# A change to a kernel

A Trainium2 kernel in raw Bass. Each change is traced through the code before it is run; then its result is given, and at the end why.

## The inputs

From the reference program:

~~~python
kernel_name = 'mk_decoder_postln_d1_seqx_r8_180b69'
~~~

The reference program's inputs, by name, type and shape:

~~~text
x: float32 [4, 256, 256]
ctx_2048: float32 [4, 256, 256]
L0_attn_W_K: float32 [16, 128, 256]
L0_attn_W_Q: float32 [16, 128, 256]
L0_attn_W_V: float32 [16, 128, 256]
L0_attn_W_O: float32 [256, 2048]
L0_xattn_q_w: float32 [256, 256]
L0_xattn_q_b: float32 [256]
L0_xattn_k_w: float32 [256, 256]
L0_xattn_k_b: float32 [256]
L0_xattn_v_w: float32 [256, 256]
L0_xattn_v_b: float32 [256]
L0_xattn_k_img_w: float32 [256, 256]
L0_xattn_k_img_b: float32 [256]
L0_xattn_v_img_w: float32 [256, 256]
L0_xattn_v_img_b: float32 [256]
L0_xattn_o_w: float32 [256, 256]
L0_xattn_o_b: float32 [256]
L0_xattn_norm_q_w: float32 [256]
L0_xattn_norm_k_w: float32 [256]
L0_xattn_norm_k_img_w: float32 [256]
L0_ffn_gate_w: float32 [256, 8]
L0_ffn_gate_b: float32 [8]
L0_ffn_w1: float32 [8, 256, 1024]
L0_ffn_b1: float32 [8, 1024]
L0_ffn_w2: float32 [8, 1024, 256]
L0_ffn_b2: float32 [8, 256]
~~~

## The kernel

This version passes the check below. Parts that the changes do not touch are left out, as marked.

~~~python
import concourse.bass as bass
from concourse import mybir
from contextlib import ExitStack
def build_decoder_layer(nc, xT_d, x_d, w_attn_d, ctxT_d, w_x_d, qb_d, kb_d, vb_d, ob_d, nq_d, nk_d,
                        gate_w_d, gate_b_d, w1_d, b1_d, w2_d, b2_d, xs_d, ys_d, out_d):
    f32 = mybir.dt.float32
    f32r = mybir.dt.float32r
    bf16 = mybir.dt.bfloat16
    u32 = mybir.dt.uint32
    i32 = mybir.dt.int32
    ALU = mybir.AluOpType
    ACT = mybir.ActivationFunctionType
    AX = mybir.AxisListType
    P = 128
    D = 256
    DC = D // P
    B = x_d.shape[1] // 2
    TT = x_d.shape[1]
    N = TT * P
    S = N // B
    PAIRS = w_attn_d.shape[0]
    H = 2 * PAIRS
    DH = P
    STEPS = H * B
    XH = 16
    XD = D // XH
    ITEMS = XH * B
    E = w1_d.shape[0]
    F = w1_d.shape[3]
    FC = F // P
    SCALE = float(DH) ** -0.5
    XSCALE = float(XD) ** -0.5
    MASKED = 1e10 * SCALE
    LN_EPS = 1e-5
    RMS_EPS = 1e-6
    PART = 512
# ... lines 37 to 40 left out
    EARLY = 2
    ctx = ExitStack()
    with ctx:
# ... lines 44 to 68 left out
        ctxT = sb(ctx, "ctxT", [P, DC, N])
        w_x = sb(ctx, "w_x", [P, 4, DC, D])
        rows_bc = sb(ctx, "rows_bc", [P, 5, D])
        vb_col = sb(ctx, "vb_col", [P, DC])
        w1 = [sb(ctx, f"w1_{i}", [P, DC, F]) for i in range(2)]
        w2 = [sb(ctx, f"w2_{i}", [P, FC, D]) for i in range(2)]
        b1 = sb(ctx, "b1", [P, E, FC])
        gate_w = sb(ctx, "gate_w", [P, DC, E])
# ... lines 77 to 89 left out
        before = sb(ctx, "before", [P, P], bf16)
# ... lines 91 to 106 left out
        xT_raw = sb(s1, "xT_raw", [P, DC, N])
        xT_hi = sb(s1, "xT_hi", [P, DC, N], f32r)
        xT_lo = sb(s1, "xT_lo", [P, DC, N], f32r)
        w_raw = sb(s1, "w_raw", [P, 4, PART])
        wqk_hi = [sb(s1, f"wqk_hi{i}", [P, PART], f32r) for i in range(2)]
        wqk_lo = [sb(s1, f"wqk_lo{i}", [P, PART], f32r) for i in range(2)]
        wv_hi = sb(s1, "wv_hi", [P, PART], f32r)
        wv_lo = sb(s1, "wv_lo", [P, PART], f32r)
# ... lines 115 to 118 left out
        V = sb(s1, "V", [P, TT, 2 * DH])
# ... lines 120 to 131 left out
        xT1 = sb(s2, "xT1", [P, DC, N])
# ... lines 133 to 137 left out
        xz = [sb(s2, f"xz{i}", [P, DC, S]) for i in range(2)]
# ... lines 139 to 163 left out
        xgT = sb(s3, "xgT", [P, DC, P])
        xg_s = sb(s3, "xg_s", [P, EARLY, D])
        w2_hi1 = sb(s3, "w2_hi1", [P, FC, D], f32r)
        w2_lo1 = sb(s3, "w2_lo1", [P, FC, D], f32r)
        ys = sb(s3, "ys", [P, D])
        w2_hi, w2_lo = (w2_hi0, w2_hi1), (w2_lo0, w2_lo1)
        s3.close()
        bank = [ctx.enter_context(nc.psum_tensor(f"bank{i}", [P, 512], f32)) for i in range(8)]
        ps_qk = bank[0:2]
        ps_s = bank[2:4]
        ps_t = bank[4]
        ps_v = bank[5]
        ps_o = bank[6]
        ps_z = bank[7]
        ps_stack = bank[0:2]
        ps_xt = bank[6:8]
        ps_pv = bank[4]
        ps_m = bank[4]
        ps_zt = bank[5]
# ... lines 183 to 190 stand in the diff
            x1_ready xt_done xt_evac
            xk_done xv_done k_ready k_ss v_ready q_done q_ready q_ss
            pool_step krs_ready stats_ready rstd_ready weights_ready ln_stats ln_rstd qrs_ready kst_ready qst_ready stk_done stk_evac_act stk_evac_dve const_ready padded v_ones
            xs_done xmax_ready xm_done xm_evac xm_in xst_done xexp_done xpv_done z_evac zt_done z_ready zb_done xz_evac
            xo_done xbias_ready xo_added ln_sums
            x2_ready x2t_done x2t_evac g_in g_done sub_ready gexp_done sel_ready rank_done slots_ready cum_ready
            xs_written xgs_in w_in0 w_in1 b2_in xg_in xgt_done xgt_ready h_done h_gelu h_hi_ready h_split w2_hi_ready w2_split y_done y_evac y_stored
            ylo_in yhi_in0 yhi_in1 yhi_in2 yhi_in3 yhi_in4 yhi_in5 yhi_in6 yhi_in7 var_ready root_ready factors_ready out_ready out_written""".split()
        s = {n: sem(n) for n in names}
        block = ctx.enter_context(nc.Block())
        def pairs_loop(eng, body):
            body(0, first_pair=True)
            with eng.Fori(1, PAIRS - 1) as p:
                body(p)
            body(PAIRS - 1, last_pair=True)
        ROUNDS = [(0, TT - 4), (TT - 4, TT - 2), (TT - 2, TT)]
        H_PARTS = (0, 3, 6)
# ... lines 208 to 216 left out
        def is_last(p):
            return isinstance(p, int) and p == PAIRS - 1
# ... lines 219 to 226 left out
        def z_needed(p, t):
            return 8 * p + (3, 4, 7, 8)[t // 2] if is_last(p) else 8 * p + 5 + t // 2
        def stack_parts(u, normed):
            k = u // 2 % 2
            parts = (stack_k, stack_q)[k][u % 2]
            if k == 1:
                hi = parts[:, :, 0:2 * XD].rearrange("p h (a d) -> p h a d", a=2)
                lo = parts[:, :, 2 * XD:3 * XD]
            else:
                hi = parts[:, :, :].rearrange("p h (a c d) -> p h a c d", a=2, c=2)[:, :, :, 0, :]
                lo = parts[:, :, XD:2 * XD]
            one = normed[:, :].rearrange("p (h d) -> p h d", h=XH)
            two = one.unsqueeze(2).to_broadcast([P, XH, 2, XD])
            return hi, lo, parts[:, :, 0:XD].bitcast(f32), one, two
        def head_rows(h):
            return slice(h % 2 * 4 * XD, (h % 2 + 1) * 4 * XD)
# ... lines 243 to 250 stand in the diff
            sp.dma_start(w_raw[:, 3, :], w_attn_d[0, :, 3, :]).then_inc(s["wo_in"], 16)
            sp.dma_start(acc[:, :, :], x_d).then_inc(s["acc_in"], 16)
            sp.wait_ge(s["wqk_split"], 1)
            sp.dma_start(w_raw[:, 0, :], w_attn_d[1, :, 0, :]).then_inc(s["wqk_in0"], 16)
            sp.wait_ge(s["wv_split"], 1)
            sp.dma_start(w_raw[:, 2, :], w_attn_d[1, :, 2, :]).then_inc(s["wv_in"], 16)
            sp.wait_ge(s["wqk_split"], 2)
            sp.dma_start(w_raw[:, 1, :], w_attn_d[1, :, 1, :]).then_inc(s["wqk_in1"], 16)
            sp.dma_start(ctxT[:, :, :], ctxT_d).then_inc(s["misc_in"], 16)
            sp.dma_start(w_x[:, :, :, :], w_x_d).then_inc(s["misc_in"], 16)
            sp.dma_start(vb_col[:, :], vb_d).then_inc(s["misc_in"], 16)
            for n, row in enumerate((qb_d, kb_d, ob_d, nq_d, nk_d)):
                sp.dma_start(rows_bc[:, n, :], row.partition_broadcast(P)).then_inc(s["misc_in"], 16)
            sp.dma_start(gate_w[:, :, :], gate_w_d).then_inc(s["g_in"], 16)
            sp.dma_start(gate_b[:, :], gate_b_d.partition_broadcast(P)).then_inc(s["g_in"], 16)
            sp.dma_start(b1[:, :, :], b1_d).then_inc(s["g_in"], 16)
            sp.wait_ge(s["x0_written"], 1)
            def next_parts(p):
                sp.wait_ge(s["wqk_split"], 2 * p + 3)
                sp.dma_start(w_raw[:, 0, :], w_attn_d[bass.ds(p + 2, 1), :, 0, :]).then_inc(s["wqk_in0"], 16)
                sp.wait_ge(s["wv_split"], p + 2)
                sp.dma_start(w_raw[:, 2, :], w_attn_d[bass.ds(p + 2, 1), :, 2, :]).then_inc(s["wv_in"], 16)
                sp.wait_ge(s["wo_split"], p + 1)
                sp.dma_start(w_raw[:, 3, :], w_attn_d[bass.ds(p + 1, 1), :, 3, :]).then_inc(s["wo_in"], 16)
                sp.dma_start(xs_d[bass.ds(p * N, N), :].rearrange("(a b) d -> a (b d)", a=P),
                             w1[0][:, :, :].rearrange("p c f -> p (c f)")).then_inc(s["slots_zeroed"], 16)
                sp.dma_start(ys_d[bass.ds((p + 1) * N, N), :].rearrange("(a b) d -> a (b d)", a=P),
                             w1[0][:, :, :].rearrange("p c f -> p (c f)")).then_inc(s["slots_zeroed"], 16)
                sp.wait_ge(s["wqk_split"], 2 * p + 4)
                sp.dma_start(w_raw[:, 1, :], w_attn_d[bass.ds(p + 2, 1), :, 1, :]).then_inc(s["wqk_in1"], 16)
# ... lines 281 to 283 left out
            sp.dma_start(w_raw[:, 3, :], w_attn_d[PAIRS - 1, :, 3, :]).then_inc(s["wo_in"], 16)
            for d, e in [(xs_d, e) for e in range(PAIRS - 2, E)] + [(ys_d, e) for e in range(PAIRS - 1, E)]:
                sp.dma_start(d[e * N:(e + 1) * N, :].rearrange("(a b) d -> a (b d)", a=P),
                             w1[0][:, :, :].rearrange("p c f -> p (c f)")).then_inc(s["slots_zeroed"], 16)
            sp.wait_ge(s["slots_zeroed"], 16 * (2 * E - 1))
# ... lines 289 to 309 left out
            lo = EARLY
            for e in range(E):
                skip = sp.value_load(first_i[0:1, e:e + 1], min_val=0, max_val=N // P - 1) if e < EARLY else 0
                hi = sp.value_load(cum_i[0:1, e:e + 1], min_val=EARLY + 1, max_val=EARLY + 3 * E)
                with sp.Fori(lo, hi) as i:
                    sp.wait_ge(s["xgt_done"], i + 1)
                    row = nc.s_assert_within((i - lo + skip) * P + e * CAP, e * CAP, (e + 1) * CAP - P,
                                             skip_runtime_bounds_check_because="an expert has at most CAP tokens")
                    sp.dma_start(xg[:, :], xs_d[bass.ds(row, P), :]).then_inc(s["xg_in"], 16)
                lo = hi
            sp.wait_ge(s["xgt_done"], lo + 1)
# ... lines 321 to 326 left out
        def _(pool):
# ... lines 328 to 333 left out
            g.memset(ident[:, :], 0.0).then_inc(s["zeroed"], 1)
            g.memset(mask[:, :], 0.0).then_inc(s["zeroed"], 1)
            g.memset(before[:, :], 0.0).then_inc(s["zeroed"], 1)
            pool.wait_ge(s["zeroed"], 3)
            g.affine_select(out=ident[:, :], in_=ident[:, :], compare_op=ALU.not_equal, fill=1.0,
                            base=0, pattern=[[-1, P]], channel_multiplier=1).then_inc(s["ident_ready"], 1)
            for at in (0, 256):
                g.affine_select(out=mask[:, at:at + P], in_=mask[:, at:at + P], compare_op=ALU.is_ge,
                                fill=MASKED, base=0, pattern=[[-1, P]],
                                channel_multiplier=1).then_inc(s["mask_ready"], 1)
            g.affine_select(out=before[:, :], in_=before[:, :], compare_op=ALU.is_ge, fill=1.0,
                            base=0, pattern=[[-1, P]], channel_multiplier=1).then_inc(s["ident_ready"], 1)
            g.memset(ones_bf[:, :], 1.0).then_inc(s["ident_ready"], 1)
            g.memset(sel[:, TT, :], 0.0).then_inc(s["ident_ready"], 1)
            g.memset(zeros_e[:, :], 0.0).then_inc(s["ident_ready"], 1)
            g.iota(iota_e[:, :], pattern=[[1, E]], base=0, channel_multiplier=0,
# ... lines 350 to 355 stand in the diff
            for i in range(2):
                g.memset(stack_k[i][:, :, 3 * XD:4 * XD].bitcast(f32), 0.0).then_inc(s["padded"], 1)
            pool.wait_ge(s["padded"], B + 2)
            for b in range(B):
                g.memset(Vd[b][:, :, :, XD:XD + 1], 1.0).then_inc(s["v_ones"], 1)
            for i in range(2):
                g.memset(stack_k[i][:, :, 3 * XD:3 * XD + 1].bitcast(f32), 1.0).then_inc(s["const_ready"], 1)
            pool.wait_ge(s["x0_written"], 1)
            g.dma_start(ys_d[0:N, :].rearrange("(a b) d -> a (b d)", a=P),
                        w1[0][:, :, :].rearrange("p c f -> p (c f)")).then_inc(s["y_stored"], 16)
            def split(part, hi, lo, hi_sem, hi_count, done):
                pool.nop(nofuse=True)
                g.tensor_copy(hi[:, :], w_raw[:, part, :]).then_inc(hi_sem, 1)
                pool.wait_ge(hi_sem, hi_count)
                g.tensor_tensor(lo[:, :], w_raw[:, part, :], hi[:, :].bitcast(f32), ALU.subtract).then_inc(done, 1)
            def split_wo(p, first_pair=False):
                pool.wait_ge(s["wo_in"], 16 * p + 16)
                if not first_pair:
                    pool.wait_ge(s["o_done"], TT * p)
                split(3, wo_hi, wo_lo, s["wo_hi_ready"], p + 1, s["wo_split"])
            def split_parts(p, first_pair=False, last_pair=False):
                if last_pair:
                    split_wo(p)
                    return
                pool.wait_ge(s["wqk_in0"], 16 * p + 32)
                pool.wait_ge(s["qk_done"], 8 * p + 4)
                split(0, wqk_hi[0], wqk_lo[0], s["wqk_hi_ready"], 2 * p + 1, s["wqk_split"])
                pool.wait_ge(s["wv_in"], 16 * p + 32)
                pool.wait_ge(s["v_done"], TT * p + TT)
                split(2, wv_hi, wv_lo, s["wv_hi_ready"], p + 1, s["wv_split"])
                split_wo(p, first_pair)
# ... lines 387 to 394 stand in the diff
                pool_steps[0] += 1
                ins.then_inc(s["pool_step"], 1)
                pool.wait_ge(s["pool_step"], pool_steps[0])
            def stack_make(u):
                b, k, j = u // 4, u // 2 % 2, u % 2
                t = 2 * b + j
                src, r = ((k_tok, krs), (q_tok, qrs))[k]
                done = s[("kst_ready", "qst_ready")[k]]
                stepped(g.tensor_scalar(kn[:, :], src[:, t, :], r[:, t:t + 1], None, ALU.mult))
                stepped(g.tensor_tensor(kn[:, :], kn[:, :], rows_bc[:, 4 - k, :], ALU.mult))
                if u >= 4:
                    pool.wait_ge(s["stk_done"], 2 * u - 6)
                elif u == 0:
                    pool.wait_ge(s["const_ready"], 4)
                hi, lo, first_hi, one, two = stack_parts(u, kn)
                stepped(g.tensor_copy(hi, two))
                g.tensor_tensor(lo, one, first_hi, ALU.subtract).then_inc(done, 1)
                pool.wait_ge(done, t + 1)
# ... lines 413 to 425 left out
            def scatter(r):
                t0, t1 = ROUNDS[r]
                if r == 0:
                    pool.wait_ge(s["slots_zeroed"], 16 * (2 * E - 1))
# ... lines 430 to 472 left out
            lo = EARLY
            for e in range(E):
                skip = pool.value_load(first_i[0:1, e:e + 1], min_val=0, max_val=N // P - 1) if e < EARLY else 0
                hi = pool.value_load(cum_i[0:1, e:e + 1], min_val=EARLY + 1, max_val=EARLY + 3 * E)
                if e == E - 1:
                    pool.wait_ge(s["y_stored"], lo * 16 + 16)
                    pool.nop(nofuse=True)
                    for t in range(TT):
                        g.indirect_dma_start(y_lo[:, t, :], None, ys_d,
                                             bass.IndirectOffsetOnAxis(ap=slot_i[:, t, 0:1], axis=0))\
                            .then_inc(s["ylo_in"], 16)
                with pool.Fori(lo, hi) as i:
                    pool.wait_ge(s["y_evac"], i + 2)
                    row = nc.s_assert_within((i - lo + skip) * P + e * CAP, e * CAP, (e + 1) * CAP - P,
                                             skip_runtime_bounds_check_because="an expert has at most CAP tokens")
                    g.dma_start(ys_d[bass.ds(row, P), :], ys[:, :]).then_inc(s["y_stored"], 16)
                lo = hi
            pool.wait_ge(s["y_stored"], lo * 16 + 16)
            pool.nop(nofuse=True)
            for t in range(TT):
                g.indirect_dma_start(y_hi[:, t, :], None, ys_d,
# ... lines 494 to 499 stand in the diff
            return ps_s[t % 2][:, 0:D] if t < 4 else ps_v[:, t % 2 * D:t % 2 * D + D]
        def q_bank(b):
            return ps_t if b < 2 else ps_v
        def stack_reads(n):
            batch, m = n // 8, n % 8
            return (6 * batch + (m + 1 if m < 4 else 5 + (m - 4) // 2), 2 * batch + (0 if m < 5 else (m - 3) // 2))
        def on_act(n):
            return n % 8 < 4 or n % 2 == 0
        @block.tensor
        def _(pe):
            mm = nc.tensor.matmul
            def three(out, lh, ll, rh, rl, start, stop):
                mm(out, lh, rh, start=start, stop=False)
                mm(out, lh, rl, start=False, stop=False)
                return mm(out, ll, rh, start=False, stop=stop)
            def qk_unit(p, hh, u, fill=False):
                n = 8 * p + 4 * hh + u
                if u == 0:
                    pe.wait_ge(s["wqk_split"], 2 * p + hh + 1)
                if not (fill and u < 2):
# ... lines 520 to 536 stand in the diff
            def scores(p, st, first_pair):
                hh, b = head_of(p, st)
                pe.wait_ge(s["qk_evac"], 8 * p + 4 * hh + 2 * (b // 2) + 2)
                if not (first_pair and st < 2):
                    pe.wait_ge(s["s_masked"], 8 * p + st - 1)
                ps, q_, k_ = ps_s[st % 2], QT[hh], KT[hh]
                at = b * S
                mm(ps[:, 0:P], q_[:, at:at + P], k_[:, at:at + P], start=True, stop=True)
                mm(ps[:, P:P + S], q_[:, at + P:at + S], k_[:, at:at + S], start=True, stop=True)\
                    .then_inc(s["s_done"], 1)
            def transposes(i, buf, fill=False):
                pe.wait_ge(s["p_norm"], i + 1)
                if not fill:
                    pe.wait_ge(s["pt_evac"], i)
                for k in range(3):
                    last = nc.tensor.transpose(ps_t[:, k * P:(k + 1) * P], Pr[buf][:, k * P:(k + 1) * P], ident[:, :])
                last.then_inc(s["pt_done"], 1)
            def pv(p, st, fill=False):
                hh, b = head_of(p, st)
                i = 8 * p + st
                pe.wait_ge(s["v_evac"], TT * p + 2 * b + 2)
                pe.wait_ge(s["pt_evac"], i + 1)
                if not fill:
                    pe.wait_ge(s["zlo_ready"], i)
                mm(ps_z[:, 0:S], V[:, 2 * b, hh * DH:(hh + 1) * DH], PT[st % 2][:, 0:S], start=True, stop=False)
                mm(ps_z[:, P:S], V[:, 2 * b + 1, hh * DH:(hh + 1) * DH], PT[st % 2][:, S:S + P],
                   start=False, stop=True).then_inc(s["pv_done"], 1)
            def o_unit(p, t, fill=False):
# ... lines 565 to 572 left out
                elif not fill:
                    pe.wait_ge(s["o_added"], TT * p + t)
                for hh in range(2):
                    last = three(ps[:, 0:D], z_hi[:, hh, t * P:(t + 1) * P], z_lo[:, hh, t * P:(t + 1) * P],
                                 wo_hi[:, hh * D:(hh + 1) * D], wo_lo[:, hh * D:(hh + 1) * D], hh == 0, hh == 1)
                last.then_inc(s["o_done"], 1)
            def xk_unit(t):
                pe.wait_ge(s["misc_in"], 16 * 8)
                pe.wait_ge(s["v_evac"], TT * PAIRS)
                if t >= 1:
                    pe.wait_ge(s["k_ready"], t)
                for c in range(DC):
                    last = mm(ps_v[:, 0:D], ctxT[:, c, t * P:(t + 1) * P], w_x[:, 1, c, :],
                              start=c == 0, stop=c == DC - 1)
                last.then_inc(s["xk_done"], 1)
            def xv_unit(t):
# ... lines 589 to 591 left out
                for c in range(DC):
                    last = mm(ps_qk[t % 2][:, 0:D], ctxT[:, c, t * P:(t + 1) * P], w_x[:, 2, c, :],
                              start=c == 0, stop=c == DC - 1)
                last.then_inc(s["xv_done"], 1)
            def attend(p, first_pair=False, last_pair=False):
                for st in range(8):
# ... lines 598 to 602 left out
                    if v_tiles:
                        v_unit(*v_tiles[0])
# ... lines 605 to 607 left out
                    if o_tiles:
                        o_unit(*o_tiles[0], fill=first_pair and st == 7)
                    if started:
                        transposes(8 * p + st - 1, (st - 1) % 2, fill=first_pair and st == 1)
                    if st < 4:
                        qk_unit(p, 1, st)
                    elif not last_pair:
                        qk_unit(p + 1, 0, st - 4)
                    else:
                        xv_unit(2 * (st - 4))
                        xv_unit(2 * (st - 4) + 1)
                    if v_tiles:
                        v_unit(*v_tiles[1])
                    if last_pair and 2 <= st < 6:
                        xk_unit(2 * (st - 2) + 1)
                    if o_tiles:
# ... lines 624 to 637 stand in the diff
            def stack_half(n):
                u, q = n // 2, n % 2
                pe.wait_ge(s[("kst_ready", "qst_ready")[u // 2 % 2]], u // 4 * 2 + u % 2 + 1)
                if n < 2:
                    pe.wait_ge(s["v_ready"], TT)
                else:
                    pe.wait_ge(s["stk_evac_act"], stack_reads(n - 2)[0])
                    if n > 6:
                        pe.wait_ge(s["stk_evac_dve"], stack_reads(n - 2)[1])
                for hp in range(4 * q, 4 * q + 4):
                    last = nc.tensor.transpose(ps_stack[q][:, (hp % 4) * P:(hp % 4 + 1) * P],
                                               (stack_k, stack_q)[u // 2 % 2][u % 2][:, 2 * hp:2 * hp + 2, :]
                                               .rearrange("p a n -> p (a n)").bitcast(f32), ident[:, :])
                last.then_inc(s["stk_done"], 1)
            def xt_unit(t):
                pe.wait_ge(s["x1_ready"], t + 1)
                if t % 4 >= 2:
                    pe.wait_ge(s["xt_evac"], t - 1 if t < 4 else 6)
                for c in range(DC):
# ... lines 657 to 659 left out
            def q_tile(b, j):
# ... lines 661 to 665 left out
                for c in range(DC):
                    last = mm(q_bank(b)[:, j * D:(j + 1) * D], xT1[:, c, t * P:(t + 1) * P], w_x[:, 0, c, :],
                              start=c == 0, stop=c == DC - 1)
# ... lines 669 to 736 left out
            def xo_unit(t):
# ... lines 738 to 746 left out
                for c in range(DC):
                    last = mm(ps_stack[t % 2][:, 0:D], xz[b % 2][:, c, (t % 2) * P:(t % 2 + 1) * P], w_x[:, 3, c, :],
                              start=c == 0, stop=c == DC - 1)
                last.then_inc(s["xo_done"], 1)
            def x2t_unit(v):
# ... lines 752 to 754 left out
                for t in (2 * v, 2 * v + 1):
                    for c in range(DC):
                        at = (t % 2 * DC + c) * P
                        last = nc.tensor.transpose(ps_stack[v % 2][:, at:at + P], acc[:, t, c * P:(c + 1) * P], ident[:, :])
                last.then_inc(s["x2t_done"], 1)
            def gate_unit(r):
# ... lines 761 to 765 left out
                for t in range(t0, t1):
                    for c in range(DC):
                        last = mm(gate_bank(r)[:, t * E * E:(t + 1) * E * E].rearrange("p (a e) -> p a e", e=E),
                                  xT1[:, c, t * P:(t + 1) * P], gate_w[:, c, :].unsqueeze(1).to_broadcast([P, E, E]),
                                  start=c == 0, stop=c == DC - 1)
# ... lines 771 to 783 left out
            def xg_transposes(i):
                if isinstance(i, int) and i < EARLY:
# ... lines 786 to 790 left out
                for c in range(DC):
                    last = nc.tensor.transpose(bank[4][:, c * P:(c + 1) * P], src[:, c * P:(c + 1) * P], ident[:, :])
                last.then_inc(s["xgt_done"], 1)
            def h_products(e, i, a, z):
# ... lines 795 to 797 left out
                for f in range(a, z):
                    pe.wait_ge(s["h_gelu"], i * FC + f + FC - 3)
                    for c in range(DC):
                        last = mm(ps_h[f % 4][:, 0:P], w1[e % 2][:, c, f * P:(f + 1) * P], xgT[:, c, :],
                                  start=c == 0, stop=c == DC - 1)
                    last.then_inc(s["h_done"], 1)
            def y_products(e, i):
# ... lines 805 to 807 left out
                for f in range(FC):
                    if f in H_PARTS:
                        pe.wait_ge(s["h_split"], i * NP + NP + 1 + H_PARTS.index(f))
                    last = three(bank[5][:, 0:D], hT_hi[:, f, :], hT_lo[:, f, :], w2_hi[e % 2][:, f, :],
# ... lines 812 to 885 left out
            y_products(0, 0)
            for e in range(1, EARLY):
                ffn_tile(e, e)
            pe.wait_ge(s["cum_ready"], 1)
            lo = EARLY
            for e in range(E):
                hi = pe.value_load(cum_i[0:1, e:e + 1], min_val=EARLY + 1, max_val=EARLY + 3 * E)
                with pe.Fori(lo, hi) as i:
                    ffn_tile(e, i)
                lo = hi
        @block.scalar
        def _(act):
            A = nc.scalar.activation
            def qk_evac(p, hh, u):
                act.wait_ge(s["qk_done"], 8 * p + 4 * hh + u + 1)
                dst = (QT if u % 2 == 0 else KT)[hh][:, u // 2 * 512:u // 2 * 512 + 512]
# ... lines 902 to 908 stand in the diff
                A(z_hi[:, hh, b * S:(b + 1) * S], ps_z[:, 0:S], ACT.Copy).then_inc(s["zhi_ready"], 1)
            def exps(p, st, first_pair):
                buf = st % 2
                act.wait_ge(s["s_masked"], 8 * p + st + 1)
                if not (first_pair and st < 2):
                    act.wait_ge(s["pt_done"], 8 * p + st - 1)
                A(Pr[buf][:, 0:P], Sm[buf][:, 0:P], ACT.Exp, bias=nmax[buf][:, 0:1], scale=-1.0,
                  accum_out=rsum[buf][:, 0:1])
                A(Pr[buf][:, P:384], Sm[buf][:, P:384], ACT.Exp, bias=nmax[buf][:, 1:2], scale=-1.0,
                  accum_out=rsum[buf][:, 1:2]).then_inc(s["exp_done"], 1)
            def k_squares(t):
                act.wait_ge(s["k_ready"], t + 1)
                if t >= 1:
                    act.wait_ge(s["k_ss"], t)
                A(junk[:, :], k_tok[:, t, :], ACT.Square, accum_out=kss[:, t:t + 1]).then_inc(s["k_ss"], 1)
            def xv_evac(t):
# ... lines 925 to 927 left out
                A(Vd[t // 2][:, t % 2, :, 0:XD], ps_qk[t % 2][:, 0:D].rearrange("p (h d) -> p h d", h=XH), ACT.Copy)\
                    .then_inc(s["v_ready"], 1)
            def evacuate(p, first_pair=False, last_pair=False):
                for st in range(8):
                    v_tiles = [(p, 4 + 2 * st), (p, 5 + 2 * st)] if st < 2 else \
                        [(p + 1, 2 * (st - 6)), (p + 1, 2 * (st - 6) + 1)] if st >= 6 and not last_pair else []
                    if st >= 2 or not first_pair:
                        z_high(*((p, st - 2) if st >= 2 else (p - 1, st + 6)))
                    if v_tiles:
                        v_evac(*v_tiles[0])
                    if last_pair and 3 <= st < 7:
                        k_squares(2 * (st - 3))
                        k_squares(2 * (st - 3) + 1)
                    exps(p, st, first_pair)
                    if st < 4:
                        qk_evac(p, 1, st)
                    elif not last_pair:
                        qk_evac(p + 1, 0, st - 4)
                    else:
                        xv_evac(2 * (st - 4))
# ... lines 948 to 953 stand in the diff
                v_evac(0, t)
            pairs_loop(act, evacuate)
            z_high(PAIRS - 1, 6)
            def stack_read(n):
                b, k, j, q = n // 8, n // 4 % 2, n // 2 % 2, n % 2
                cols = slice(j * P, (j + 1) * P)
                if not on_act(n):
                    return
                act.wait_ge(s["stk_done"], n + 1)
                A((XK, QS)[k][b % 3][:, 4 * q:4 * q + 4, cols], ps_stack[q][:, :].rearrange("p (a n) -> p a n", a=4),
                  ACT.Copy).then_inc(s["stk_evac_act"], 1)
            def q_squares(t):
                act.wait_ge(s["q_ready"], t // 2 + 1)
                if t >= 1:
                    act.wait_ge(s["q_ss"], t)
                else:
# ... lines 970 to 972 left out
                A(junk[:, :], q_tok[:, t, :], ACT.Square, accum_out=qss[:, t:t + 1]).then_inc(s["q_ss"], 1)
            def q_root(a, z):
                act.wait_ge(s["q_ss"], z)
                A(qrs[:, a:z], qss[:, a:z], ACT.Sqrt, scale=1.0 / D / XSCALE ** 2, bias=eps_q[:, 0:1])\
                    .then_inc(s["root_ready"], 1)
            def xt_evac(t):
                act.wait_ge(s["xt_done"], t + 1)
                A(xT1[:, :, t * P:(t + 1) * P], xt_bank(t).rearrange("p (c n) -> p c n", c=DC),
                  ACT.Copy).then_inc(s["xt_evac"], 1)
            def xt_evac_two(t):
                act.wait_ge(s["xt_done"], t + 2)
                A(xT1[:, :, t * P:(t + 2) * P].rearrange("p c (t n) -> p t c n", t=2),
                  ps_v[:, :].rearrange("p (t c n) -> p t c n", t=2, c=DC), ACT.Copy).then_inc(s["xt_evac"], 2)
            def m_evac(u):
# ... lines 987 to 989 left out
                A(xnmT[u % 2][0:8, :], ps_m[0:8, S:S + P], ACT.Copy).then_inc(s["xm_evac"], 1)
            def x_exps(j):
# ... lines 992 to 994 left out
                A(xPT[j % 8][:, :, :], ps_xt[j % 2][:, :].rearrange("p (a n) -> p a n", a=2), ACT.Exp)\
                    .then_inc(s["xexp_done"], 1)
            def z_evac(g):
# ... lines 998 to 1000 left out
                A(zt[g % 2][:, :], ps_pv[:, 0:S], ACT.Copy).then_inc(s["z_evac"], 1)
            def xz_evac(u):
# ... lines 1003 to 1006 left out
                A(xz[b % 2][:, u % 2, :], ps_zt[:, 0:S], ACT.Identity, bias=vb_col[:, u % 2:u % 2 + 1])\
                    .then_inc(s["xz_evac"], 1)
            def x2t_evac(v):
                act.wait_ge(s["x2t_done"], v + 1)
                A(xT1[:, :, 2 * v * P:(2 * v + 2) * P].rearrange("p c (t n) -> p t c n", t=2),
                  ps_stack[v % 2][:, :].rearrange("p (t c n) -> p t c n", t=2, c=DC), ACT.Copy).then_inc(s["x2t_evac"], 1)
            def w2_high(e, a=0, z=FC):
                act.wait_ge(s[f"w_in{e % 2}"], 32 * (e // 2 + 1))
                for f in range(a, z, 2):
                    last = A(w2_hi[e % 2][:, f:f + 2, :], w2[e % 2][:, f:f + 2, :], ACT.Copy)
                if z == FC:
                    last.then_inc(s["w2_hi_ready"], 1)
            def gate_exp():
                act.wait_ge(s["sub_ready"], 1)
                A(probs[:, :, :], probs[:, :, :], ACT.Exp).then_inc(s["gexp_done"], 1)
            def late_sums():
                half = TT // 2
                act.wait_ge(s["o_added"], TT * PAIRS)
                act.wait_ge(s["q_ss"], 2)
                for t in range(half, TT):
                    if t > half:
                        act.wait_ge(s["ln_sums"], t - half)
                    A(junk[:, :], acc[:, t, :], ACT.Identity, accum_out=ln_sum[:, t - half:t - half + 1])\
                        .then_inc(s["ln_sums"], 1)
                act.wait_ge(s["ln_sums"], half)
                A(ln_neg[:, :], ln_sum[:, :], ACT.Copy, scale=-1.0 / D).then_inc(s["ln_sums"], 1)
            def late_squares(a, z):
                half = TT // 2
                act.wait_ge(s["q_ss"], half)
                for t in range(a, z):
                    act.wait_ge(s["ln_sums"], t + 1)
                    A(junk[:, :], acc[:, t, :], ACT.Square, bias=ln_neg[:, t - half:t - half + 1],
                      accum_out=ln_sq[:, t - half:t - half + 1]).then_inc(s["ln_sums"], 1)
            def late_root():
                act.wait_ge(s["ln_sums"], TT + 1)
                A(rstd[:, TT // 2:TT], ln_sq[:, :], ACT.Sqrt, scale=1.0 / D, bias=eps_ln[:, 0:1])\
                    .then_inc(s["root_ready"], 1)
            def norm_root(count, a, z):
                act.wait_ge(s["var_ready"], count)
                A(rstd[:, a:z], mv[:, a:z, 1], ACT.Sqrt, bias=eps_ln[:, 0:1]).then_inc(s["root_ready"], 1)
# ... lines 1047 to 1051 left out
            A(krs[:, 4:TT], kss[:, 4:TT], ACT.Sqrt, scale=1.0 / D, bias=eps_rms[:, 0:1]).then_inc(s["root_ready"], 1)
            act.wait_ge(s["misc_in"], 16 * 8)
# ... lines 1054 to 1063 left out
            for i in range(STEPS_X):
# ... lines 1065 to 1079 left out
                if i == 5:
                    late_squares(6, TT)
                    late_root()
                    A(warm[:, :], eps_rms[:, :], ACT.Exp)
# ... lines 1084 to 1092 left out
                if i == ITEMS + LAG:
                    A(warm[:, :], eps_rms[:, :], ACT.Sqrt)
# ... lines 1095 to 1101 left out
            A(warm[:, :], eps_rms[:, :], ACT.Gelu_apprx_tanh)
            act.wait_ge(s["g_in"], 16 * 3)
            def gelus(e, i):
                for f in range(FC):
# ... lines 1106 to 1108 left out
                    A(hT[:, f, :], ps_h[f % 4][:, 0:P], ACT.Gelu_apprx_tanh, bias=b1[:, e, f:f + 1])\
# ... lines 1110 to 1113 left out
            lo = EARLY
            for e in range(E):
                hi = act.value_load(cum_i[0:1, e:e + 1], min_val=EARLY + 1, max_val=EARLY + 3 * E)
                if 1 <= e < E - 1:
                    act.wait_ge(s["y_done"], lo + 1)
# ... lines 1119 to 1121 left out
                with act.Fori(lo, hi) as i:
                    gelus(e, i)
                if EARLY <= e + 1 < E:
                    w2_high(e + 1)
                lo = hi
            for g in range(TT // 2):
                norm_root(3 + g, 2 * g, 2 * g + 2)
                act.wait_ge(s["factors_ready"], g + 1)
                for t in (2 * g, 2 * g + 1):
                    A(acc[:, t, :], acc[:, t, :], ACT.Identity, scale=rstd[:, t:t + 1], bias=shift[:, t:t + 1])\
                        .then_inc(s["out_ready"], 1)
        @block.vector
        def _(dve):
            v = nc.vector
            chain_count = [0]
            def chained(ins):
                chain_count[0] += 1
                ins.then_inc(s["chain"], 1)
                dve.wait_ge(s["chain"], chain_count[0])
# ... lines 1141 to 1155 stand in the diff
                dve.wait_ge(s["s_done"], 8 * p + st + 1)
                if not (first_pair and st < 2):
                    dve.wait_ge(s["exp_done"], 8 * p + st - 1)
                dve.nop(nofuse=True)
                for a, z in ((0, P), (P, 384)):
                    last = v.tensor_tensor_reduce(out=Sm[buf][:, a:z], in0=ps_s[buf][:, a:z], in1=mask[:, a:z],
                                                  scale=1.0, scalar=BIG, op0=ALU.add, op1=ALU.min,
                                                  accum_out=nmax[buf][:, (a > 0):(a > 0) + 1])
                last.then_inc(s["s_masked"], 1)
            def pt_evac(i, buf, fill=False):
                dve.wait_ge(s["pt_done"], i + 1)
                if not fill:
                    dve.wait_ge(s["pv_done"], i - 1)
                v.tensor_copy(PT[buf][:, :], ps_t[:, 0:384]).then_inc(s["pt_evac"], 1)
            def o_add(p, t, start=False):
                m = TT * p + t
# ... lines 1172 to 1175 left out
            def z_low(p, st):
                hh, b = head_of(p, st)
                dve.wait_ge(s["zhi_ready"], 8 * p + st + 1)
                cols = slice(b * S, (b + 1) * S)
                v.tensor_tensor(z_lo[:, hh, cols], ps_z[:, 0:S], z_hi[:, hh, cols].bitcast(f32), ALU.subtract)\
# ... lines 1181 to 1188 left out
            def k_add(t):
                dve.wait_ge(s["xk_done"], t + 1)
                if t == 0:
                    dve.wait_ge(s["misc_in"], 16 * 8)
                v.tensor_tensor(k_tok[:, t, :], ps_v[:, 0:D], rows_bc[:, 1, :], ALU.add).then_inc(s["k_ready"], 1)
            def soften(p, first_pair=False, last_pair=False):
                for st in range(8):
# ... lines 1196 to 1208 left out
                        o_add(*o_tiles[0], start=first_pair)
                    if st > 0 or not first_pair:
                        pt_evac(8 * p + st - 1, (st - 1) % 2, fill=first_pair and st < 3)
                    normalise(8 * p + st, st % 2)
                    if last_pair and 2 <= st < 6:
                        k_add(2 * (st - 2) + 1)
                    if last_pair and st == 6:
                        rows_stats(0, 2, "ln_stats")
            def rows_stats(a, z, ready):
                dve.wait_ge(s["o_added"], TT * (PAIRS - 1) + z)
                for t in range(a, z):
                    last = v.bn_stats(stats[:, t, :], acc[:, t, :])
                chained(last)
                for t in range(a, z):
                    last = v.bn_aggr(mv[:, t, :], stats[:, t, :])
                last.then_inc(s[ready], 1)
# ... lines 1225 to 1238 stand in the diff
            def stack_make(u):
                t = u % 2
                if t == 1:
                    dve.wait_ge(s["qst_ready"], 1)
                chained(v.scalar_tensor_tensor(out=qn[:, :], in0=q_tok[:, t, :], scalar=qrs[:, t:t + 1],
                                               in1=rows_bc[:, 3, :], op0=ALU.mult, op1=ALU.mult))
                dve.wait_ge(s["const_ready"], 4)
                hi, lo, first_hi, one, two = stack_parts(u, qn)
                chained(v.tensor_copy(hi, two))
                v.tensor_tensor(lo, one, first_hi, ALU.subtract).then_inc(s["qst_ready"], 1)
            def stack_read(n):
                b, k, j, q = n // 8, n // 4 % 2, n // 2 % 2, n % 2
                cols = slice(j * P, (j + 1) * P)
                if on_act(n):
                    return
                dve.wait_ge(s["stk_done"], n + 1)
                v.tensor_copy(QS[b % 3][:, 4 * q:4 * q + 4, cols],
# ... lines 1256 to 1259 left out
            def norm_apply(t, ready):
                v.tensor_scalar(acc[:, t, :], acc[:, t, :], mv[:, t, 0:1], rstd[:, t:t + 1],
                                ALU.subtract, ALU.mult).then_inc(ready, 1)
# ... lines 1263 to 1310 left out
            def gate_select(r):
# ... lines 1312 to 1314 left out
                for k, oneh in enumerate((first, second)):
# ... lines 1316 to 1322 left out
            def gate_shift():
                v.tensor_tensor(probs[:, :, :], logits[:, :, :], over_all(top[:, :, 0]), ALU.subtract)\
# ... lines 1325 to 1349 left out
            def count_tiles():
# ... lines 1351 to 1354 left out
                chained(v.tensor_tensor(full_f[:, :], slot[:, ROUNDS[1][1], 0:EARLY], iota_slot[:, 0:EARLY], ALU.subtract))
                chained(v.tensor_scalar(full_f[:, :], full_f[:, :], P - 0.5, None, ALU.is_ge))
                chained(v.tensor_tensor(tiles_f[:, 0:EARLY], first_f[:, 0:EARLY], full_f[:, :], ALU.subtract))
                chained(v.tensor_scalar(tiles_f[:, 0:EARLY], tiles_f[:, 0:EARLY], 1.0, None, ALU.max))
                chained(v.tensor_tensor(first_f[:, :], first_f[:, :], tiles_f[:, :], ALU.subtract))
# ... lines 1360 to 1362 left out
            def xgt_evac(count_done):
                dve.wait_ge(s["xgt_done"], count_done)
                v.tensor_copy(xgT[:, :, :], bank[4][:, 0:D].rearrange("p (c n) -> p c n", c=DC))\
                    .then_inc(s["xgt_ready"], 1)
            def w2_low(e):
                dve.wait_ge(s["w2_hi_ready"], e + 1)
                for f in range(0, FC, 2):
                    last = v.tensor_tensor(w2_lo[e % 2][:, f:f + 2, :], w2[e % 2][:, f:f + 2, :],
                                           w2_hi[e % 2][:, f:f + 2, :].bitcast(f32), ALU.subtract)
                last.then_inc(s["w2_split"], 1)
            def h_splits(i):
                for q in range(NP):
                    part = slice(H_PARTS[q], (H_PARTS + (FC,))[q + 1])
                    dve.wait_ge(s["h_gelu"], i * FC + FC + part.stop)
                    if q == 0:
                        dve.wait_ge(s["y_done"], i + 1)
                    v.tensor_copy(hT_hi[:, part, :], hT[:, part, :]).then_inc(s["h_hi_ready"], 1)
                    dve.wait_ge(s["h_hi_ready"], i * NP + q + 1)
                    v.tensor_tensor(hT_lo[:, part, :], hT[:, part, :], hT_hi[:, part, :].bitcast(f32),
                                    ALU.subtract).then_inc(s["h_split"], 1)
# ... lines 1383 to 1492 left out
            lo = EARLY
            for e in range(E):
                hi = dve.value_load(cum_i[0:1, e:e + 1], min_val=EARLY + 1, max_val=EARLY + 3 * E)
                if e >= EARLY:
                    w2_low(e)
                with dve.Fori(lo, hi) as i:
# ... lines 1499 to 1501 left out
                lo = hi
# ... lines 1503 to 1507 left out
            def factors(g):
                two = slice(2 * g, 2 * g + 2)
# ... lines 1510 to 1533 left out
    P = 128
# ... lines 1535 to 1578 left out
~~~

## The check

Each version is built for the chip and then run in the instruction-level simulator with its race detector on. The run must end, and the outputs must be finite and agree with the reference within bounds. A version can fail by a data race, a semaphore race, a deadlock, NaN or inf, wrong values, a read of memory that it has not written, or a refusal by the build. The simulator fills memory that was never written with NaN and refuses most reads of bytes that still belong to an earlier tile. The race detector takes semaphore waits and drains, with what follows from them, as order. Queue order serves between TensorE's matmuls and transposes, except in the row-tile case below; on another engine it does not order a compute instruction's write after an earlier compute instruction's read, whatever the distance. It also counts as data races, when nothing orders them, two engines on one PSUM bank and 32-partition quadrant, reads included; two matmuls from different row tiles of one tiling mode into one bank and quadrant; and two Pool instructions in which different Q7 cores both read or both write the same 16 partitions, the cores being counted from each operand's start partition. A wait on an engine's compute instruction covers its earlier compute instructions. Most reads of SBUF or PSUM bytes last written under another tensor's name are refused, padding included.

## Change 1, to the kernel above

~~~diff
--- before.py
+++ after.py
@@ -183,8 +183,8 @@
         ps_rank = bank[2]
         ps_gate = bank[3]
         ps_h = (bank[0], bank[1], bank[6], bank[7])
-        names = """x_in0 x_in1 acc_in wqk_in0 wqk_in1 wv_in wo_in misc_in
-            x0_written slots_zeroed
+        names = """x_in00 x_in01 x_in1 acc_in wqk_in0 wqk_in1 wv_in wo_in misc_in
+            x0_written slots_zeroed x_hi_act w_hi_act
             zeroed ident_ready mask_ready x_split wqk_hi_ready wqk_split wv_hi_ready wv_split wo_hi_ready wo_split
             qk_done qk_evac v_done v_evac s_done s_masked exp_done rinv_ready p_norm pt_done pt_evac
             pv_done zhi_ready zlo_ready o_done o_added chain
@@ -243,8 +243,8 @@
         @block.sync
         def _(sp):
             half = N // 2
-            sp.dma_start(xT_raw[:, :, 0:half], xT_d[:, :, 0:half]).then_inc(s["x_in0"], 16)
-            sp.dma_start(w_raw[:, 0, :], w_attn_d[0, :, 0, :]).then_inc(s["wqk_in0"], 16)
+            for c in range(DC):
+                sp.dma_start(xT_raw[:, c, 0:half], xT_d[:, c, 0:half]).then_inc(s[f"x_in0{c}"], 16)
             sp.dma_start(xT_raw[:, :, half:N], xT_d[:, :, half:N]).then_inc(s["x_in1"], 16)
             sp.dma_start(w_raw[:, 2, :], w_attn_d[0, :, 2, :]).then_inc(s["wv_in"], 16)
             sp.dma_start(w_raw[:, 1, :], w_attn_d[0, :, 1, :]).then_inc(s["wqk_in1"], 16)
@@ -350,6 +350,8 @@
                    allow_small_or_imprecise_dtypes=True).then_inc(s["ident_ready"], 1)
             g.iota(iota_slot[:, :], pattern=[[CAP, E]], base=0, channel_multiplier=0,
                    allow_small_or_imprecise_dtypes=True).then_inc(s["ident_ready"], 1)
+            pool.wait_ge(s["wqk_split"], 2)
+            pool.wait_ge(s["wv_split"], 1)
             g.memset(w1[0][:, :, :], 0.0).then_inc(s["x0_written"], 1)
             for b in range(B):
                 g.memset(Vd[b][:, :, :, XD:2 * XD], 0.0).then_inc(s["padded"], 1)
@@ -387,8 +389,6 @@
                 pool.wait_ge(s["wqk_in1"], 16 * p + 32)
                 pool.wait_ge(s["qk_done"], 8 * p + 8)
                 split(1, wqk_hi[1], wqk_lo[1], s["wqk_hi_ready"], 2 * p + 2, s["wqk_split"])
-            pool.wait_ge(s["wqk_split"], 2)
-            pool.wait_ge(s["wv_split"], 1)
             pairs_loop(pool, split_parts)
             pool_steps = [0]
             def stepped(ins):
@@ -494,6 +494,8 @@
                                      bass.IndirectOffsetOnAxis(ap=slot_i[:, t, 1:2], axis=0)).then_inc(s[f"yhi_in{t}"], 16)
         def o_bank(p, t):
             return ps_v if is_last(p) and t in (5, 7) else ps_o
+        def v_bank(p, t):
+            return ps_o if isinstance(p, int) and p == 0 and t % 2 == 1 else ps_v
         def gate_bank(r):
             return ps_stack[0] if r == 0 else ps_gate
         def xt_bank(t):
@@ -520,17 +522,22 @@
                     pe.wait_ge(s["qk_evac"], n - 1)
                 cols = slice(u // 2 * 512, u // 2 * 512 + 512)
                 for c in range(DC):
+                    if fill:
+                        pe.wait_ge(s["x_split"], u // 2 * DC + c + 1)
                     a = u % 2 * 256 + c * P
                     last = three(ps_qk[u % 2][:, :], wqk_hi[hh][:, a:a + P], wqk_lo[hh][:, a:a + P],
                                  xT_hi[:, c, cols], xT_lo[:, c, cols], c == 0, c == DC - 1)
                 last.then_inc(s["qk_done"], 1)
-            def v_unit(p, t, fill=False):
+            def v_unit(p, t):
                 if t == 0:
                     pe.wait_ge(s["wv_split"], p + 1)
-                if not (fill and t == 0):
+                if isinstance(p, int) and p == 0:
+                    if t >= 2:
+                        pe.wait_ge(s["v_evac"], t - 1)
+                else:
                     pe.wait_ge(s["v_evac"], TT * p + t)
                 for c in range(DC):
-                    last = three(ps_v[:, 0:D], xT_hi[:, c, t * P:(t + 1) * P], xT_lo[:, c, t * P:(t + 1) * P],
+                    last = three(v_bank(p, t)[:, 0:D], xT_hi[:, c, t * P:(t + 1) * P], xT_lo[:, c, t * P:(t + 1) * P],
                                  wv_hi[:, c * 256:(c + 1) * 256], wv_lo[:, c * 256:(c + 1) * 256],
                                  c == 0, c == DC - 1)
                 last.then_inc(s["v_done"], 1)
@@ -624,14 +631,10 @@
                         o_unit(*o_tiles[1])
                     if started:
                         pv(prev_p, prev, fill=first_pair and st == 1)
-            pe.wait_ge(s["x_split"], 2)
-            for u in range(2):
+            for u in range(4):
                 qk_unit(0, 0, u, fill=True)
-            pe.wait_ge(s["x_split"], 4)
-            for u in range(2, 4):
-                qk_unit(0, 0, u)
             for t in range(4):
-                v_unit(0, t, fill=True)
+                v_unit(0, t)
             pe.wait_ge(s["ident_ready"], 7)
             pairs_loop(pe, attend)
             transposes(STEPS - 1, 1)
@@ -902,7 +905,7 @@
                 A(dst, ps_qk[u % 2][:, :], ACT.Copy, scale=1.0 if u % 2 == 0 else -SCALE).then_inc(s["qk_evac"], 1)
             def v_evac(p, t):
                 act.wait_ge(s["v_done"], TT * p + t + 1)
-                A(V[:, t, :], ps_v[:, 0:D], ACT.Copy).then_inc(s["v_evac"], 1)
+                A(V[:, t, :], v_bank(p, t)[:, 0:D], ACT.Copy).then_inc(s["v_evac"], 1)
             def z_high(p, st):
                 hh, b = head_of(p, st)
                 act.wait_ge(s["pv_done"], 8 * p + st + 1)
@@ -948,6 +951,20 @@
                         xv_evac(2 * (st - 4) + 1)
                     if v_tiles:
                         v_evac(*v_tiles[1])
+            act.dma_start(w_raw[:, 0, :], w_attn_d[0, :, 0, :]).then_inc(s["wqk_in0"], 16)
+            def high_x(half, c):
+                act.wait_ge(s["x_in1" if half else "x_in01"], 16)
+                cols = slice(half * 512, (half + 1) * 512)
+                A(xT_hi[:, c, cols], xT_raw[:, c, cols], ACT.Copy).then_inc(s["x_hi_act"], 1)
+            def high_w(part, hi, loaded):
+                act.wait_ge(s[loaded], 16)
+                A(hi[:, :], w_raw[:, part, :], ACT.Copy).then_inc(s["w_hi_act"], 1)
+            high_w(0, wqk_hi[0], "wqk_in0")
+            high_x(0, 1)
+            high_x(1, 0)
+            high_x(1, 1)
+            high_w(2, wv_hi, "wv_in")
+            high_w(1, wqk_hi[1], "wqk_in1")
             for u in range(4):
                 qk_evac(0, 0, u)
             for t in range(4):
@@ -1141,15 +1158,11 @@
             def inverse(dst, count):
                 dve.wait_ge(s["root_ready"], count)
                 return v.reciprocal(dst, dst)
-            def split_x(half):
+            def low_x(half, c):
                 cols = slice(half * 512, (half + 1) * 512)
-                dve.wait_ge(s[f"x_in{half}"], 16)
-                for c in range(DC):
-                    chained(v.tensor_copy(xT_hi[:, c, cols], xT_raw[:, c, cols]))
-                    v.tensor_tensor(xT_lo[:, c, cols], xT_raw[:, c, cols], xT_hi[:, c, cols].bitcast(f32),
-                                    ALU.subtract).then_inc(s["x_split"], 1)
-            def split_w(part, hi, lo, done):
-                chained(v.tensor_copy(hi[:, :], w_raw[:, part, :]))
+                v.tensor_tensor(xT_lo[:, c, cols], xT_raw[:, c, cols], xT_hi[:, c, cols].bitcast(f32),
+                                ALU.subtract).then_inc(s["x_split"], 1)
+            def low_w(part, hi, lo, done):
                 v.tensor_tensor(lo[:, :], w_raw[:, part, :], hi[:, :].bitcast(f32), ALU.subtract).then_inc(done, 1)
             def mask_max(p, st, first_pair):
                 buf = st % 2
@@ -1225,14 +1238,18 @@
             v.memset(eps_ln[:, :], LN_EPS)
             v.memset(eps_rms[:, :], RMS_EPS)
             v.memset(eps_q[:, :], RMS_EPS / XSCALE ** 2)
-            split_x(0)
-            dve.wait_ge(s["wqk_in0"], 16)
-            split_w(0, wqk_hi[0], wqk_lo[0], s["wqk_split"])
-            split_x(1)
-            dve.wait_ge(s["wv_in"], 16)
-            split_w(2, wv_hi, wv_lo, s["wv_split"])
-            dve.wait_ge(s["wqk_in1"], 16)
-            split_w(1, wqk_hi[1], wqk_lo[1], s["wqk_split"])
+            dve.wait_ge(s["x_in00"], 16)
+            chained(v.tensor_copy(xT_hi[:, 0, 0:512], xT_raw[:, 0, 0:512]))
+            low_x(0, 0)
+            dve.wait_ge(s["w_hi_act"], 1)
+            low_w(0, wqk_hi[0], wqk_lo[0], s["wqk_split"])
+            for n, (half, c) in enumerate(((0, 1), (1, 0), (1, 1))):
+                dve.wait_ge(s["x_hi_act"], n + 1)
+                low_x(half, c)
+            dve.wait_ge(s["w_hi_act"], 2)
+            low_w(2, wv_hi, wv_lo, s["wv_split"])
+            dve.wait_ge(s["w_hi_act"], 3)
+            low_w(1, wqk_hi[1], wqk_lo[1], s["wqk_split"])
             dve.wait_ge(s["mask_ready"], 2)
             dve.wait_ge(s["acc_in"], 16)
             pairs_loop(dve, soften)
~~~

### Trace

1. Hunks in order.
 - Names: `x_in0` becomes `x_in00 x_in01`; `x_hi_act` and `w_hi_act` are added.
 - SP: the first half of `xT_raw` loads as two DMAs, one per chunk; the load of `w_raw[:, 0, :]` leaves this queue.
 - Pool: the waits on `wqk_split` 2 and `wv_split` 1 move from before `pairs_loop` to before the memset of `w1[0]`.
 - New `v_bank`: bank 6 for pair 0's odd tiles, otherwise bank 5.
 - PE: `qk_unit` with `fill` waits `x_split` per chunk; `v_unit` uses `v_bank` and new `v_evac` counts; the prologue runs four units with `fill`.
 - ACT: `v_evac` reads `v_bank`; ACT issues the `w_raw[:, 0, :]` DMA and writes five high parts.
 - DVE: one high part remains, plus all the low parts.

2. Sizes: `half = N // 2` and the fixed 512 columns agree for TT = 8, N = 1024, as the passing code's `half * 512` did. DC = 2, so `f"x_in0{c}"` gives exactly `x_in00` and `x_in01`. The semaphore list grows by three, to roughly 130 names, under the 256 on the core, of which some are reserved. No printed line still names `x_in0`.

3. Loads. `act.dma_start(w_raw[:, 0, :], ...)` is issued from ACT, which the skill allows as a hardware-generated DMA; the dtype does not change. Destinations are disjoint: parts 2, 1 and 3 come from SP, part 0 from ACT. Can two DMAs be in flight on `wqk_in0`? SP's pair-1 load follows `sp.wait_ge(s["wqk_split"], 1)`. That value comes from `low_w(0)` after `w_hi_act` 1, and `high_w(0)` waited for `wqk_in0` 16. So the first DMA has reached its full count before the second is issued, and the wait for 16 has already passed. Pool's wait for 32 then means both.

4. Does SP overwrite a part ACT still reads? Part 0: `wqk_split` 1 follows `w_hi_act` 1, which is raised at completion of the ACT read. Part 2: `wv_split` 1 follows `w_hi_act` 2, from `high_w(2)`. Part 1: `wqk_split` 2 follows `w_hi_act` 3, from `high_w(1)`. DVE's own reads are the instructions that raise the split semaphores. All three refills are ordered. `wv_in` and `wqk_in1` likewise get their second increments only after ACT's waits for 16.

5. DVE's x parts. It waits `x_in00`, writes `xT_hi[:, 0, 0:512]` under `chained`, then `low_x(0, 0)` makes `x_split` 1. ACT's x order is (0,1), (1,0), (1,1), giving `x_hi_act` 1, 2, 3. DVE's enumeration is ((0, 1), (1, 0), (1, 1)) with waits n + 1 = 1, 2, 3, the same sequence. DVE also reads `xT_raw` there without its own DMA wait. ACT waited `x_in01` before (0,1) and `x_in1` before (1,0) and (1,1), so the landed data is ordered through ACT's completion. `x_split` reaches 2, 3, 4.

6. Write legality. `A(xT_hi..., ACT.Copy)` writes an f32r SBUF tile from fp32, the same form as `A(z_hi[...], ps_z..., ACT.Copy)`, with an SBUF source that ACT can read. The low part subtracts whatever was written, through `.bitcast(f32)`, so hi + lo is consistent whichever engine rounds. All operands start at partition 0, so DVE's two SBUF inputs share a quadrant.

7. PE prologue. Unit u waits `x_split >= u // 2 * DC + c + 1`: u = 0 and 1 wait 1 then 2; u = 2 and 3 wait 3 then 4. These match (half, c) in step 5. u = 0 also waits `wqk_split` 1, after `w_hi_act` 1, so ACT's `wqk_hi[0]` is visible. Does `fill=True` on u = 2 drop the bank wait? The guard is `if not (fill and u < 2)`, so u = 2 waits `qk_evac` 1 and u = 3 waits 2, protecting banks 0 and 1. `v_unit(0, 0)` waits `wv_split` 1, which covers `wv_hi` from ACT; the `x_split` 4 wait came earlier on PE.

8. `v_unit` in pair 0. t = 0 uses bank 5, t = 1 bank 6, neither with an evacuation wait, both first uses. t = 2 goes to bank 5 and waits `v_evac` 1, the read of tile 0. t = 3 goes to bank 6 and waits 2, the read of tile 1. t = 7 waits 6, the read of tile 5. ACT reads tile t only after `v_done` t + 1 and picks the same bank from the same function. While PE writes t + 1, ACT reads the other bank, so there is no collision.

9. Handover to pair 1. `v_unit(1, 0)`, issued from `attend(0)` at st 6, takes the else branch: it waits `v_evac` 8 and writes bank 5. ACT's `v_evac(1, 0)` also reads `ps_v`. Inside `Fori`, p is not a Python int, so both sides take `ps_v` and count TT * p + t. The last pair is int but not 0, so the same holds.

10. Bank 6 is also `ps_o`. Can the first `o_unit(0, 0, fill=True)`, which skips `o_added`, overwrite tile 7 before ACT has read it? `o_unit`'s head is left out. `z_needed(0, 0)` is 5, so that output needs steps 0 to 4, and the fill flag puts it at st 7. PE has by then executed `pv` for b = 3 of the first head, after `pe.wait_ge(s["v_evac"], TT * p + 2 * b + 2)` = 8. That is the read of tile 7, so bank 6 is free. DVE's `o_add` reads only after `o_done`, later again. `ps_xt` and `ps_h` use bank 6 much later.

11. Pool's moved waits: can they close a cycle? `wqk_split` 2 and `wv_split` 1 come from DVE, which needs ACT's high parts and the x loads. ACT's high parts wait only on DMAs issued without waits. DVE waits `mask_ready` only afterwards, and the masks precede the moved waits. PE's `ident_ready` 7 counts ident, before, ones_bf, sel, zeros_e, iota_e, iota_slot, all issued earlier. SP waits for `x0_written`, but it has already issued every load the start needs. No cycle.

12. Does any Pool work lose its guard? The waits now sit earlier in the same program, so `split(0, ...)` still follows both, and the increment to `wqk_split` 3 still follows 2. Pool's overwrite of `wqk_hi[0]` is also after ACT's write, through `wqk_split`. The memsets of `Vd` and `stack_k` finish later, but `xv_evac` into `Vd` belongs to the last pair, after PE used parts Pool split behind `pool.wait_ge(s["padded"], B + 2)`. `w1[0]` is read only after `x0_written`.

13. DVE's chain. Fewer `chained` calls shift every later value, but `chain_count[0]` computes them. The `eps_*` memsets precede instructions whose completions ACT waits on long before its root activations. ACT's evacuations start after its high parts, and PE needs only DVE's results, so they cannot block.

14. Weighing. No unmet wait, shared count or stale operand appeared. The riskiest new access is pair 0's odd V tiles in bank 6 ahead of the output product; `pv`'s wait for `v_evac` 8 closes it. Next is ACT's read of `w_raw` against SP's refills, closed by `w_hi_act` before each split increment. What remains is the unprinted lines. The forecast is that the version passes.

Verdict before the run: it passes the check (chance of passing: 92 in 100).

### Result

The version passed the check. It also gave the right result on a Trainium2 chip.

## Why change 1 passed

A near version failed with a semaphore race:

~~~text
SemaphoreRace: DVE (I-5814) waits for semaphore $100 x_in0 >= 16, which can be met by SP (I-52) (incremented it to 16) and also by SP (I-53) (incremented it to 32): on hardware the wait may pass after either.
~~~

From that version to this one:

~~~diff
--- before.py
+++ after.py
@@ -184,5 +184,5 @@
         ps_gate = bank[3]
         ps_h = (bank[0], bank[1], bank[6], bank[7])
-        names = """x_in0 x_in1 acc_in wqk_in0 wqk_in1 wv_in wo_in misc_in
+        names = """x_in00 x_in01 x_in1 acc_in wqk_in0 wqk_in1 wv_in wo_in misc_in
             x0_written slots_zeroed x_hi_act w_hi_act
             zeroed ident_ready mask_ready x_split wqk_hi_ready wqk_split wv_hi_ready wv_split wo_hi_ready wo_split
@@ -245,5 +245,5 @@
             half = N // 2
             for c in range(DC):
-                sp.dma_start(xT_raw[:, c, 0:half], xT_d[:, c, 0:half]).then_inc(s["x_in0"], 16)
+                sp.dma_start(xT_raw[:, c, 0:half], xT_d[:, c, 0:half]).then_inc(s[f"x_in0{c}"], 16)
             sp.dma_start(xT_raw[:, :, half:N], xT_d[:, :, half:N]).then_inc(s["x_in1"], 16)
             sp.dma_start(w_raw[:, 2, :], w_attn_d[0, :, 2, :]).then_inc(s["wv_in"], 16)
@@ -954,5 +954,5 @@
             act.dma_start(w_raw[:, 0, :], w_attn_d[0, :, 0, :]).then_inc(s["wqk_in0"], 16)
             def high_x(half, c):
-                act.wait_ge(s[f"x_in{half}"], (16, 32)[c] if half == 0 else 16)
+                act.wait_ge(s["x_in1" if half else "x_in01"], 16)
                 cols = slice(half * 512, (half + 1) * 512)
                 A(xT_hi[:, c, cols], xT_raw[:, c, cols], ACT.Copy).then_inc(s["x_hi_act"], 1)
@@ -1239,5 +1239,5 @@
             v.memset(eps_rms[:, :], RMS_EPS)
             v.memset(eps_q[:, :], RMS_EPS / XSCALE ** 2)
-            dve.wait_ge(s["x_in0"], 16)
+            dve.wait_ge(s["x_in00"], 16)
             chained(v.tensor_copy(xT_hi[:, 0, 0:512], xT_raw[:, 0, 0:512]))
             low_x(0, 0)
~~~

The first half of `xT_raw` now arrives by two SP DMAs, and DVE starts on chunk 0 without waiting for chunk 1. That is where the change could most easily break.

In the near version both DMAs incremented `x_in0`, while DVE waited only for 16. The message names that wait: DVE I-5814 can be met by SP I-52 (to 16) or by I-53 (to 32). The rule comes from the message and also from the DMA page of the Trainium skill: DMAs issued on one queue need not complete in issue order, and a count of 16 can be made up of engine completions from both. The `tensor_copy` of chunk 0 could then read bytes that have not landed. ACT's wait for 32 was unambiguous, since it needs both transfers.

Here `.then_inc(s[f"x_in0{c}"], 16)` gives each chunk its own semaphore. DVE waits `x_in00` for 16, and ACT waits `x_in01` for 16 before chunk 1; each has one incrementing DMA. DVE's `low_x(0, 1)` reads `xT_raw` behind `x_hi_act` 1, which follows ACT's wait.

`x_in1` and the weight semaphores are safe too: each first wait for 16 passes before the refill is issued, or there is no refill.

The trace in hindsight. The forecast was right. Steps 2 and 5 decided it for the input loads: distinct names, and a landed DMA behind every read. Neither says outright that each new semaphore has a single incrementing DMA; steps 3 and 4 treat that question only for `wqk_in0`, `wv_in` and `wqk_in1`.

Step 1 is false in "writes five high parts": ACT writes six, three by `high_w` and three by `high_x`. Step 13 is false in "PE needs only DVE's results": `qk_unit` also waits on ACT's `qk_evac`, 1 for u = 2 and 2 for u = 3. No cycle follows, because ACT's high parts wait only on DMAs.

Step 9 (the place of `v_unit(1, 0)`) and step 10 (`head_of`, the output tiles, `o_add`'s wait) rested partly on left-out lines. The pass settles the bank 6 handover for the checker.

To carry over. When one load is split into several DMAs so that a consumer can start on the first piece, check that each piece has its own semaphore, that the consumer waits for the full sum, or that each later piece's increment is ordered after the consumer's wait or after the increments that the wait counts; otherwise a partial count on a shared semaphore does not say which piece landed.
